# A change to a kernel

A Trainium2 kernel in raw Bass. Each change is traced through the code before it is run; then its result is given, and at the end why.

## The inputs

From the reference program:

~~~python
kernel_name = 'mk_cond_seq_d4_seqx_r8_60dc20'
~~~

The reference program's inputs, by name, type and shape:

~~~text
x: float32 [32, 32, 128]
cond_1024: float32 [32, 128]
L0_cond_ln_g: float32 [128]
L0_cond_ln_b: float32 [128]
L0_cond_Wg: float32 [128, 128]
L0_cond_bg: float32 [128]
L0_cond_Wb: float32 [128, 128]
L0_cond_bb: float32 [128]
L0_cond_Wqkv: float32 [384, 128]
L0_cond_bqkv: float32 [384]
L0_cond_Wp: float32 [128, 128]
L0_cond_bp: float32 [128]
L0_cond_W1: float32 [512, 128]
L0_cond_b1: float32 [512]
L0_cond_W2: float32 [128, 512]
L0_cond_b2: float32 [128]
L1_cond_ln_g: float32 [128]
L1_cond_ln_b: float32 [128]
L1_cond_W1: float32 [128, 128]
L1_cond_b1: float32 [128]
L1_cond_W2: float32 [128, 4096]
L1_cond_b2: float32 [4096]
L2_cond_g1: float32 [1]
L2_cond_g2: float32 [1]
L2_cond_gq: float32 [1]
L2_cond_gk: float32 [1]
L2_cond_Wqkv: float32 [384, 128]
L2_cond_bqkv: float32 [384]
L2_cond_Wproj: float32 [128, 128]
L2_cond_bproj: float32 [128]
L2_cond_Wfc1: float32 [512, 128]
L2_cond_bfc1: float32 [512]
L2_cond_Wfc2: float32 [128, 512]
L2_cond_bfc2: float32 [128]
L2_cond_Wada: float32 [768, 128]
L2_cond_bada: float32 [768]
L3_cond_W_ada: float32 [128, 128]
L3_cond_b_ada: float32 [128]
L3_cond_ln1_g: float32 [128]
L3_cond_ln1_b: float32 [128]
L3_cond_Wqkv: float32 [3072, 128]
L3_cond_qn_g: float32 [64]
L3_cond_qn_b: float32 [64]
L3_cond_kn_g: float32 [64]
L3_cond_kn_b: float32 [64]
L3_cond_Wout: float32 [128, 1024]
L3_cond_mlp_g: float32 [128]
L3_cond_mlp_b: float32 [128]
L3_cond_Wgate: float32 [8, 128]
L3_cond_fc1s: float32 [8, 512, 128]
L3_cond_b1s: float32 [8, 512]
L3_cond_fc2s: float32 [8, 128, 512]
L3_cond_b2s: float32 [8, 128]
~~~

## The kernel

This version passes the check below. Parts that the changes do not touch are left out, as marked.

~~~python
import math
from contextlib import ExitStack
import numpy as np
import concourse.bass as bass
from concourse import mybir
F32 = mybir.dt.float32
BF16 = mybir.dt.bfloat16
I32 = mybir.dt.int32
ALU = mybir.AluOpType
ACT = mybir.ActivationFunctionType
AX_X = mybir.AxisListType.X
P = 128
B, N, D = 32, 32, 128
TOK = B * N
HALF = TOK // 2
NT = TOK // P
TH = NT // 2
BT = P // N
BH = B // 2
NH, HD = 16, 8
NG = 4
VW = HD + 1
RANK = 8
FF = 512
NC = FF // P
HA = 6
FILL = 3
BETWEEN = 9
STEPS0 = BETWEEN + 1
STEPS2 = 7
H3, HD3 = 16, 64
C3 = H3 * HD3 // P
W3 = H3 * HD3
E = 8
CAP = TOK // E
TE = NT * E
EPS = 1e-5
EPS_N = 1e-12
LN_SCALE = 2.0 ** 24
DIG = 8
NCAND = P // E
XW = D + E
VEC = ["l0_bg", "l0_bb", "l0_lng", "l0_lnb", "l0_bq", "l0_bk", "l0_bv", "l0_bp",
# ... lines 44 to 48 left out
VCOL = {n: i for i, n in enumerate(VEC)}
NV = len(VEC)
def build(nc, xT, condT, vec, w0, consts, w1, w2, w3, wm1, wm2, b1s, b2s, l1b2, cands, tril, out):
    ctx = ExitStack()
    with ctx:
        def sb(name, cols, dt=F32, parts=P):
            return ctx.enter_context(nc.sbuf_tensor(name, [parts, cols], dt))
        sems = {}
        def sem(name):
            if name not in sems:
                sems[name] = ctx.enter_context(nc.semaphore(name))
            return sems[name]
        PS = ctx.enter_context(nc.psum_tensor("PS", [P, 8, 512], F32))
        XA = sb("XA", TOK)
        XB = sb("XB", TOK)
        CD = sb("CD", P)
        V = sb("V", NV)
        W0 = sb("W0", 6 * P)
        CO = sb("CO", 5 * P + BH + NH)
        W1 = sb("W1", P + 4 * RANK * P)
        W1B = sb("W1B", 4 * RANK)
        W2 = sb("W2", 3 * P + P + FF + FF + 6 * P)
        W3S = sb("W3S", P + 3 * W3 + W3 + E)
        FC1 = W1[:, P:P + E * FF]
        FC2 = sb("FC2", E * FF)
        B1 = sb("B1", E * NC)
        B2 = sb("B2", E * P)
        CU = sb("CU", DIG, I32)
        TRI = sb("TRI", 2 * TE + P)
        ident = CO[:, 0:P]
        centre = CO[:, P:2 * P]
        mean_m = CO[:, 2 * P:3 * P]
        mean8 = CO[:, 3 * P:4 * P]
        iota1 = CO[:, 4 * P:5 * P]
        bmask = CO[:, 5 * P:5 * P + BH]
        hmask = CO[:, 5 * P + BH:5 * P + BH + NH]
        def vcol(name, a=0, b=P):
            return V[a:b, VCOL[name]:VCOL[name] + 1]
        WK = sb("WK", 4 * TOK)
        T_, SQ, RS, HN = (WK[:, i * TOK:(i + 1) * TOK] for i in range(4))
        QT = sb("QT", TOK)
        AR1 = sb("AR1", 8 * TOK)
        AR2 = sb("AR2", 8 * TOK)
        KBD = AR1[:, 0:2 * NH * P].rearrange("p (b h n) -> p b h n", b=2, h=NH)
        HID = AR1[:, 4 * TOK:8 * TOK].rearrange("p (c n) -> p c n", c=NC)
        QK3 = AR1[:, 4 * TOK:8 * TOK].rearrange("p (b s c n) -> p b s c n", b=2, s=2, c=C3)
        VBD = AR2[:, 0:NT * NH * BT * VW].rearrange("p (t h b d) -> p t h b d", t=NT, h=NH, b=BT)
        V3 = AR2[:, 5 * TOK:5 * TOK + 3 * W3].rearrange("p (b n) -> p b n", b=3)
        PTB = sb("PTB", 2 * H3 * P)
        PTB3 = PTB[:, :].rearrange("p (b h n) -> p b h n", b=2, h=H3)
        EX = sb("EX", 2 * 512)
        EXB = EX[:, :].rearrange("p (b n) -> p b n", b=2)
        PT = sb("PT", 2 * 512)
        PTt = PT[:, :].rearrange("p (b n) -> p b n", b=2)
        MX = sb("MX", 2 * NH)
        REC = sb("REC", 2 * NH)
        ON = sb("ON", P)
        OA = sb("OA", TOK)
        O3 = OA[:, :].rearrange("p (c n) -> p c n", c=C3)
        ST = sb("ST", 4 * 2 * H3)
        EPSC = sb("EPSC", 4)
        CN = sb("CN", 6 * P)
        HC = sb("HC", P)
        GG = sb("GG", B)
        GB = sb("GB", B)
        GM = sb("GM", B)
        AW = sb("AW", 4 * B * RANK)
        AW4 = AW[:, :].rearrange("p (w b r) -> p w b r", w=4, b=B)
        BTT = sb("BTT", 4 * P)
        SC = sb("SC", P)
        ADA = sb("ADA", 6 * B)
        ADA6 = ADA[:, :].rearrange("p (s b) -> p s b", s=6)
        SH3 = sb("SH3", B)
        BP = sb("BP", 4)
        WPC = sb("WPC", P)
        KM = sb("KM", 1)
        IDLE = sb("IDLE", 512, BF16)
        SQ3 = AR1[:, 0:TOK], AR1[:, TOK:2 * TOK]
        QK3N = AR1[:, 2 * TOK:3 * TOK], AR1[:, 3 * TOK:4 * TOK]
        XT = PT[:, :].rearrange("p (t d) -> p t d", t=NT)
        XN = HN.rearrange("p (t d) -> p t d", t=NT)
        RX = T_.rearrange("p (t d) -> p t d", t=NT)
        HS = EX[:, :]
        GT = sb("GT", TE)
        LG = sb("LG", TE)
        G16 = PTB[:, 0:TOK]
        JK = PTB[:, TOK:TOK + TOK // 2].bitcast(BF16)
        GE = QT[0:TE, 0:6 * P]
        ONE = QT[0:TE, 6 * P:7 * P]
        SM = sb("SM", TE)
        CT = sb("CT", 8)
        CI = sb("CI", 4, I32)
        MS = sb("MS", 80)
        PRED = sb("PRED", 2, BF16)
        CB = sb("CB", 3 * P, BF16)
        OHB = AR1[:, 0:4 * TOK].bitcast(BF16).rearrange("p (t e n) -> p t e n", t=NT, e=E)
        OTB = AR2[:, 0:4 * TOK].bitcast(BF16).rearrange("p (e t n) -> p e t n", e=E, t=NT)
        XS = AR1[:, 4 * TOK:4 * TOK + 3 * NT * XW // 2].bitcast(BF16).rearrange("p (w t n) -> p w t n", w=3, t=NT)
        GR = AR1[:, 6 * TOK:6 * TOK + E * XW].rearrange("p (e n) -> p e n", e=E)
        YS = AR2[:, 4 * TOK:4 * TOK + 3 * TOK // 2].bitcast(BF16).rearrange("p (w e n) -> p w e n", w=3, e=E)
        YF = RS.rearrange("p (e n) -> p e n", e=E)
        YR = SQ.rearrange("p (e n) -> p e n", e=E)
        XG = OA[:, :]
        def gates(hf):
            return GT[:, hf * TH * E:(hf + 1) * TH * E].rearrange("p (t e) -> p t e", e=E).unsqueeze(2).broadcast_to([P, TH, NCAND, E])
        def gx(hf):
            return RS[:, hf * HALF:(hf + 1) * HALF].rearrange("p (t c e) -> p t c e", c=NCAND, e=E)
        OUT = XB[:, :]
        def half(ap, hf):
            return ap[:, hf * HALF:(hf + 1) * HALF]
        def bview(ap):
            return ap.rearrange("p (b n) -> p b n", b=BH)
        def bb(ap, hf):
            return ap[:, hf * BH:(hf + 1) * BH].unsqueeze(2).broadcast_to([P, BH, N])
        def bank(i):
            return PS[:, i, :]
        def tail_banks(a, hf):
            return [(bank(0), bank(1)), (bank(2), bank(3)), (bank(6), bank(7))][hf * (1 + a)]
        def ms_bank(k, hf):
            return bank(2 + hf) if k == 0 else tail_banks(k // 3, hf)[k == 3]
        def centred_bank(k, hf):
            return bank(hf) if k == 0 else tail_banks(k // 3, hf)[1]
        def av_out(n):
            return PS[:, 6 + n % 2, 0:BT * NG * VW].rearrange("p (b g d) -> p b g d", b=BT, g=NG)
        ATT_START = (0, TH + FILL + BETWEEN)
        TAIL_START = tuple(a + TH + FILL for a in ATT_START)
        STEPS = TAIL_START[1] + TH + STEPS2
        START3 = STEPS - 5
        def tiles_at(step, lag):
            for a, start in enumerate(ATT_START):
                if 0 <= step - start - lag < NT:
                    return [NT * a + step - start - lag]
            return []
        def tails_at(step):
            r = []
            for a, steps in enumerate((STEPS0, STEPS2)):
                for hf in ((1, 0) if step < TAIL_START[a] + TH + 2 else (0, 1)):
                    j = step - TAIL_START[a] - TH * hf
                    if 0 <= j < steps:
                        r.append((a, hf, j))
            return r
        block = ctx.enter_context(nc.Block())
        @block.sync
        def _(sp):
            sp.dma_start(XA[:, :], xT).then_inc(sem("ld_x"), 16)
            sp.dma_start(CD[:, :], condT).then_inc(sem("ld_first"), 16)
            sp.dma_start(V[:, :], vec).then_inc(sem("ld_first"), 16)
            sp.dma_start(W0[:, :], w0).then_inc(sem("ld_w0"), 16)
            sp.dma_start(W1[:, 0:P], w1[:, 0:P]).then_inc(sem("ld_w1h"), 16)
            sp.dma_start(W2[:, :], w2).then_inc(sem("ld_w2"), 16)
# ... lines 199 to 213 left out
        def _(pool):
            nc.gpsimd.memset(IDLE[:, :], 0.0).then_inc(sem("idle_set"), 1)
            nc.gpsimd.memset(EPSC[:, 0:1], EPS).then_inc(sem("eps_set"), 1)
            nc.gpsimd.memset(EPSC[:, 1:2], 0.5 * math.log(LN_SCALE)).then_inc(sem("eps_set"), 1)
            nc.gpsimd.memset(EPSC[:, 2:3], 0.0).then_inc(sem("eps_set"), 1)
            nc.gpsimd.memset(AR2[:, 0:NT * NH * BT * VW], 0.0).then_inc(sem("vbd_zero"), 1)
            pool.wait_ge(sem("vbd_zero"), 1)
            for b in range(BT):
                nc.gpsimd.memset(VBD[32 * b:32 * b + 32, :, :, b, HD:VW].rearrange("p t h d -> p (t h) d"), 1.0).then_inc(sem("vbd_ones"), 1)
                pool.wait_ge(sem("vbd_ones"), b + 1)
            pool.wait_ge(sem("ld_co"), 16)
            for n in range(2 * NT):
                for hf in range(2):
                    if n == NT:
                        pool.wait_ge(sem("h1"), hf + 1)
                        nc.gpsimd.tensor_tensor(bview(half(HN, hf)), bview(half(XB, hf)), bb(GB, hf), ALU.add).then_inc(sem("h1_shift"), 1)
                hf = n % NT // TH
                pool.wait_ge(sem("k_sb"), 2 * (n // NT) + hf + 1)
                if n >= 2:
                    pool.wait_ge(sem("scores"), n - 1)
                c = n % NT * P
                nc.gpsimd.tensor_tensor(KBD[:, n % 2, HA:NH, :], SQ[:, c:c + P].unsqueeze(1).broadcast_to([P, NH - HA, P]),
                                        hmask[:, HA:NH].unsqueeze(2).broadcast_to([P, NH - HA, P]), ALU.mult).then_inc(sem("kbd_p"), 1)
            nc.gpsimd.memset(PTB[:, :], 0.0).then_inc(sem("ptb_zero"), 1)
            g = nc.gpsimd
            def split(src, rest, parts, tag, n):
                if len(parts) == 3:
                    g.tensor_copy(parts[0], src).then_inc(sem(tag + "_a"), 1)
                    pool.wait_ge(sem(tag + "_a"), n)
                g.tensor_tensor(rest, src, parts[0], ALU.subtract).then_inc(sem(tag + "_b"), 1)
                pool.wait_ge(sem(tag + "_b"), n)
                g.tensor_copy(parts[-2], rest).then_inc(sem(tag + "_c"), 1)
                pool.wait_ge(sem(tag + "_c"), n)
                return g.tensor_tensor(parts[-1], rest, parts[-2], ALU.subtract)
            pool.wait_ge(sem("gate"), 1)
# ... lines 249 to 253 left out
            for e in range(E):
                pool.wait_ge(sem("yw"), 2 * e + 2)
                g.tensor_tensor(YF[:, e, :], YR[:, e, :], YS[:, 0, e, :], ALU.subtract).then_inc(sem("yr"), 1)
                pool.wait_ge(sem("yr"), e + 1)
                g.tensor_copy(YS[:, 1, e, :], YF[:, e, :]).then_inc(sem("ym"), 1)
                pool.wait_ge(sem("ym"), e + 1)
                g.tensor_tensor(YS[:, 2, e, :], YF[:, e, :], YS[:, 1, e, :], ALU.subtract).then_inc(sem("ys"), 1)
        @block.tensor
        def _(pe):
            mm = pe.matmul
            def keep_busy(n, b_):
                for _ in range(n):
                    mm(bank(b_), IDLE[:, 0:P], IDLE[:, :], start=True, stop=True)
            def conditioning():
                pe.wait_ge(sem("ld_w0"), 16)
                mm(PS[:, 4, 0:P], W0[:, 0:P], CD[:, :], start=True, stop=True)
                mm(PS[:, 4, P:2 * P], W0[:, P:2 * P], CD[:, :], start=True, stop=True).then_inc(sem("c_gb"), 1)
            def hidden_conditioning():
                pe.wait_ge(sem("c_ln"), 1)
                pe.wait_ge(sem("ld_w1h"), 16)
                mm(PS[:, 7, 2 * P:3 * P], W1[:, 0:P], CN[:, 4 * P:5 * P], start=True, stop=True).then_inc(sem("c_h"), 1)
            def later_conditioning(s):
                if s == 0:
# ... lines 277 to 286 left out
                    mm(PS[:, 1, 3 * P:3 * P + 1], W0[:, 5 * P:6 * P], vcol("l0_bv"), start=True, stop=True)
                    mm(PS[:, 1, 3 * P + 1:3 * P + 2], W2[:, 3 * P:4 * P], vcol("l2_bv"), start=True, stop=True).then_inc(sem("c_bv"), 1)
                elif s <= 4:
                    w = s - 1
# ... lines 291 to 299 left out
                    m.then_inc(sem("w_low"), 1)
                elif s == 5:
                    pe.wait_ge(sem("low_sb"), 4)
                    mm(PS[:, 3, 0:1], centre, BP[:, 0:1], start=True, stop=True).then_inc(sem("c_bc"), 1)
                    for i, w in enumerate((1, 3)):
                        for hf in range(2):
                            m = pe.transpose(PS[:, 2, (2 * i + hf) * P:(2 * i + hf + 1) * P],
                                             AW[:, (w * 2 + hf) * P:(w * 2 + hf + 1) * P], ident)
                    m.then_inc(sem("low_t"), 1)
            def scores(n):
                c = n % NT * P
                pe.wait_ge(sem("q_sb"), n // TH + 1)
                pe.wait_ge(sem("kbd_a"), n + 1)
                pe.wait_ge(sem("kbd_p"), n + 1)
                if n >= 2:
                    pe.wait_ge(sem("shifted"), n - 1)
                for b in range(BT):
                    m = mm(PS[32 * b:32 * b + 32, 4 + n % 2, :], QT[:, c + 32 * b:c + 32 * b + 32],
                           KBD[:, n % 2, :, 32 * b:32 * b + 32], start=True, stop=True)
                m.then_inc(sem("scores"), 1)
            def weighted_values(n):
                pe.wait_ge(sem("pt"), n + 1)
                pe.wait_ge(sem("vbd"), 4 * (n // TH + 1))
                if n >= 2:
                    pe.wait_ge(sem("normed"), n - 1)
                for g in range(NG):
                    for hh in range(NG):
                        h = NG * g + hh
                        m = mm(av_out(n)[32 * hh:32 * hh + 32, :, g, :], PTt[:, n % 2, h * 32:h * 32 + 32],
                               VBD[:, n % NT, h, :, :], start=True, stop=True)
                m.then_inc(sem("av"), 1)
            def tail0(hf, j):
                p, q = tail_banks(0, hf)
                if j == 0:
                    pe.wait_ge(sem("low_tsb"), 2)
                    pe.wait_ge(sem("wpc"), 1)
                    mm(q, centre, half(XA, hf), start=True, stop=False)
                    pe.wait_ge(sem("oT"), TH * (hf + 1))
                    mm(q, WPC[:, :], half(OA, hf), start=False, stop=True).then_inc(sem("centred"), 1)
                    mm(p, W0[:, 5 * P:6 * P], half(OA, hf), start=True, stop=True).then_inc(sem("proj"), 1)
                elif j == 1:
                    pe.wait_ge(sem("h1"), hf + 1)
                    pe.wait_ge(sem("squared"), 2 + hf + 1)
                    mm(p, mean_m, half(SQ, hf), start=True, stop=True).then_inc(sem("meansq"), 1)
                elif j == 2:
                    pe.wait_ge(sem("x_done"), hf + 1)
# ... lines 346 to 358 left out
                elif j == 6:
                    pe.wait_ge(sem("squared"), 4 + hf + 1)
                    mm(p, mean_m, half(SQ, hf), start=True, stop=True).then_inc(sem("meansq"), 1)
                elif j == 7:
                    pe.wait_ge(sem("hn"), 2 + hf + 1)
                    mm(p, W2[:, 0:P], half(HN, hf), start=True, stop=True).then_inc(sem("q_ps"), 1)
                    mm(q, W2[:, P:2 * P], half(HN, hf), start=True, stop=True).then_inc(sem("k_ps"), 1)
                elif j == 8:
                    pe.wait_ge(sem("qb"), hf + 1)
                    pe.wait_ge(sem("q_sq"), hf + 1)
                    mm(p, mean8, half(SQ, hf), start=True, stop=True).then_inc(sem("q_ms"), 1)
                    pe.wait_ge(sem("kb"), hf + 1)
                    pe.wait_ge(sem("k_sq"), hf + 1)
# ... lines 372 to 375 left out
            def values(a, hf, Wt, b):
                for i in range(TH):
                    t = hf * TH + i
                    m = mm(PS[:, b, i * P:(i + 1) * P], HN[:, t * P:(t + 1) * P], Wt[:, 2 * P:3 * P], start=True, stop=True)
                m.then_inc(sem("v_ps"), 1)
            def tail2(hf, j):
                p, q = tail_banks(1, hf)
                if j == 0:
                    pe.wait_ge(sem("oT"), NT + TH * (hf + 1))
                    mm(p, W2[:, 3 * P:4 * P], half(OA, hf), start=True, stop=True).then_inc(sem("proj"), 1)
                elif j == 1:
                    pe.wait_ge(sem("squared"), 6 + hf + 1)
                    mm(q, mean_m, half(SQ, hf), start=True, stop=True).then_inc(sem("meansq"), 1)
                elif j in (2, 3):
                    pe.wait_ge(sem("hn"), 4 + hf + 1)
# ... lines 391 to 406 left out
                elif j == 6:
                    pe.wait_ge(sem("squared"), 8 + hf + 1)
                    mm(p, mean_m, half(SQ, hf), start=True, stop=True).then_inc(sem("meansq"), 1)
            pe.wait_ge(sem("idle_set"), 1)
            keep_busy(14, 6)
            pe.wait_ge(sem("ld_co"), 16)
            pe.wait_ge(sem("ld_x"), 16)
            for hf in range(2):
                mm(bank(hf), centre, half(XA, hf), start=True, stop=True).then_inc(sem("centred"), 1)
            pe.wait_ge(sem("ld_first"), 32)
            mm(PS[:, 7, 0:P], centre, CD[:, :], start=True, stop=True).then_inc(sem("c_cen"), 1)
            for hf in range(2):
                pe.wait_ge(sem("squared"), hf + 1)
                mm(bank(2 + hf), mean_m, half(SQ, hf), start=True, stop=True).then_inc(sem("meansq"), 1)
                if hf == 0:
                    conditioning()
            pe.wait_ge(sem("c_sq"), 1)
            mm(PS[:, 7, P:2 * P], mean_m, CN[:, 0:P], start=True, stop=True).then_inc(sem("c_var"), 1)
            keep_busy(10, 6)
            for hf in range(2):
                pe.wait_ge(sem("hn"), hf + 1)
                mm(bank(4 + hf), W0[:, 2 * P:3 * P], half(HN, hf), start=True, stop=True).then_inc(sem("q_ps"), 1)
                if hf == 1:
                    pe.wait_ge(sem("c_gelu"), 1)
                mm(bank(6 + hf), W0[:, 3 * P:4 * P], half(HN, hf), start=True, stop=True).then_inc(sem("k_ps"), 1)
                values(0, hf, W0[:, 2 * P:5 * P], 2 + hf)
                if hf == 0:
                    hidden_conditioning()
            def early(step):
                for n in tiles_at(step, 0):
                    scores(n)
                for n in tiles_at(step, 2):
                    weighted_values(n)
                later_conditioning(step)
                for a, hf, j in tails_at(step):
                    (tail2 if a else tail0)(hf, j)
            for step in range(START3):
# ... lines 444 to 449 left out
            def queries(t):
                pe.wait_ge(sem("hn"), 6 + (1 if t < TH else 2))
                if t >= 1:
                    pe.wait_ge(sem("q3n"), t)
                for i in range(2):
                    m = mm(bank(i), HN[:, t * P:(t + 1) * P], WQ3[:, i * 512:(i + 1) * 512], start=True, stop=True)
                m.then_inc(sem("q3"), 1)
            def keys(t):
                if t >= 1:
                    pe.wait_ge(sem("k3n"), t)
                for i in range(2):
                    m = mm(bank(2 + i), HN[:, t * P:(t + 1) * P], WK3[:, i * 512:(i + 1) * 512], start=True, stop=True)
                m.then_inc(sem("k3"), 1)
            def values3(t):
                if t >= 1:
                    pe.wait_ge(sem("k3t"), 2 * t)
                for i in range(2):
                    m = mm(bank(4 + i), HN[:, t * P:(t + 1) * P], WV3[:, i * 512:(i + 1) * 512], start=True, stop=True)
                m.then_inc(sem("v3"), 1)
            def turn(t, src, ready, n_ready, free, n_free, done):
                pe.wait_ge(sem(ready), n_ready)
                for k in range(2):
                    pe.wait_ge(sem(free), n_free[k])
                    for c in range(4 * k, 4 * k + 4):
                        m = pe.transpose(PS[:, 4 + k, (c % 4) * P:(c % 4 + 1) * P], src[:, c * P:(c + 1) * P], ident)
                    m.then_inc(sem(done), 1)
# ... lines 476 to 508 left out
            def out3(t):
                pe.wait_ge(sem("o3"), 2 * t + 2)
                for c in range(C3):
                    m = mm(PS[:, 7, 256:256 + P], WO3[:, c * P:(c + 1) * P], O3[:, c, :], start=(c == 0), stop=(c == C3 - 1))
                m.then_inc(sem("out3"), 1)
            def tail(t):
                pe.wait_ge(sem("x3"), t + 1)
                mm(PS[:, 6, 256:256 + E], XA[:, t * P:(t + 1) * P], W3S[:, P + 4 * W3:P + 4 * W3 + E], start=True, stop=True)
                pe.transpose(PS[:, 6, 384:512], XA[:, t * P:(t + 1) * P], ident).then_inc(sem("tail"), 1)
# ... lines 518 to 623 left out
        def _(act):
            A = nc.scalar.activation
            eps, half_ln, zero = (EPSC[:, i:i + 1] for i in range(3))
            ln_done = [0]
            def rsqrt(out_, in_, w_in, n_in, scale, bias, out_bias, tag, n):
                act.wait_ge(sem(w_in), n_in)
                ln_done[0] += 1
                A(out_, in_, ACT.Ln, bias=bias, scale=scale).then_inc(sem("ln_done"), 1)
                act.wait_ge(sem("ln_done"), ln_done[0])
                A(out_, out_, ACT.Exp, bias=out_bias, scale=-0.5).then_inc(sem(tag), 1)
            def norm_sq(k, hf):
                act.wait_ge(sem("centred"), {0: 0, 1: 2, 4: 4}[k] + hf + 1)
                A(half(SQ, hf), centred_bank(k, hf), ACT.Square).then_inc(sem("squared"), 1)
            def norm_sq_of(x, hf, w, n_w):
                act.wait_ge(sem(w), n_w)
                A(half(SQ, hf), half(x, hf), ACT.Square).then_inc(sem("squared"), 1)
            def norm_rs(k, hf):
                n = 2 * k + hf + 1
                if k in (2, 3):
                    rsqrt(half(RS, hf), half(RS, hf), "floored", 2 * (k - 2) + hf + 1, LN_SCALE, zero, half_ln, "rstd", n)
                else:
                    rsqrt(half(RS, hf), ms_bank(k, hf), "meansq", n, 1.0, eps, zero, "rstd", n)
            def exp_rows(n):
                act.wait_ge(sem("shifted"), n + 1)
                A(EXB[:, n % 2, :], EXB[:, n % 2, :], ACT.Exp).then_inc(sem("exped"), 1)
            def masked_keys(n):
                act.wait_ge(sem("k_sb"), n // TH + 1)
                if n >= 2:
                    act.wait_ge(sem("scores"), n - 1)
                c = n % NT * P
                for h in range(HA):
                    m = A(KBD[:, n % 2, h, :], SQ[:, c:c + P], ACT.Identity, scale=hmask[:, h:h + 1])
                m.then_inc(sem("kbd_a"), 1)
            def values_out(a, hf, b_):
                act.wait_ge(sem("v_ps"), 2 * a + hf + 1)
                for b in range(BT):
                    r = slice(32 * b, 32 * b + 32)
                    A(VBD[r, hf * TH:(hf + 1) * TH, :, b, 0:HD],
                      PS[r, b_, :].rearrange("p (t h d) -> p t h d", t=TH, h=NH), ACT.Identity).then_inc(sem("vbd"), 1)
            def tail0(hf, j):
                p, q = tail_banks(0, hf)
                if j == 0:
                    act.wait_ge(sem("bias_centred"), 1)
                    act.wait_ge(sem("centred"), 2 + hf + 1)
                    A(half(SQ, hf), q, ACT.Square, bias=BP[:, 2:3]).then_inc(sem("squared"), 1)
                elif j == 1:
                    norm_rs(1, hf)
# ... lines 671 to 676 left out
                elif j == 5:
                    act.wait_ge(sem("y4"), hf + 1)
                    A(half(SQ, hf), q, ACT.Square).then_inc(sem("squared"), 1)
                elif j == 6:
                    norm_rs(2, hf)
                elif j == 7:
                    act.wait_ge(sem("q_ps"), 2 + hf + 1)
                    A(half(SQ, hf), p, ACT.Square, bias=vcol("l2_bq")).then_inc(sem("q_sq"), 1)
                    A(half(QT, hf), p, ACT.Identity, bias=vcol("l2_bq")).then_inc(sem("qb"), 1)
                    act.wait_ge(sem("k_ps"), 2 + hf + 1)
                    A(half(XB, hf), q, ACT.Square, bias=vcol("l2_bk")).then_inc(sem("k_sq"), 1)
                    A(half(T_, hf), q, ACT.Identity, bias=vcol("l2_bk")).then_inc(sem("kb"), 1)
                elif j == 8:
                    rsqrt(half(RS, hf), half(RS, hf), "q_floor", hf + 1, LN_SCALE, zero, half_ln, "q_rs", hf + 1)
# ... lines 691 to 693 left out
            def tail2(hf, j):
# ... lines 695 to 701 left out
                elif j in (2, 3):
                    for c in ((0, 1) if j == 2 else (2, 3)):
                        act.wait_ge(sem("fc1_ps"), NC * hf + c + 1)
                        A(half(HID[:, c, :], hf), p if c % 2 == 0 else q, ACT.Gelu_apprx_tanh,
                          bias=vcol(f"l2_bfc1_{c}")).then_inc(sem("hid"), 1)
                    if j == 3:
                        nc.scalar.preload_act_table_set("natural_log_exp_and_others")
                elif j == 5:
                    norm_sq(4, hf)
                elif j == 6:
                    norm_rs(4, hf)
            nc.scalar.dma_start(CO[:, :], consts).then_inc(sem("ld_co"), 16)
            nc.scalar.preload_act_table_set("natural_log_exp_and_others")
            act.wait_ge(sem("eps_set"), 3)
            norm_sq(0, 0)
            norm_sq(0, 1)
            act.wait_ge(sem("c_cen"), 1)
            A(CN[:, 0:P], PS[:, 7, 0:P], ACT.Square).then_inc(sem("c_sq"), 1)
            norm_rs(0, 0)
            A(CN[:, 5 * P:6 * P], CD[:, :], ACT.Exp, scale=-1.0).then_inc(sem("c_exp"), 1)
            rsqrt(CN[:, P:2 * P], PS[:, 7, P:2 * P], "c_var", 1, 1.0, eps, zero, "c_rs", 1)
            norm_rs(0, 1)
            act.wait_ge(sem("ld_first"), 32)
            act.wait_ge(sem("c_h"), 1)
            A(HC[:, :], PS[:, 7, 2 * P:3 * P], ACT.Gelu, bias=vcol("l1_b1")).then_inc(sem("c_gelu"), 1)
            nc.scalar.preload_act_table_set("natural_log_exp_and_others")
            for hf in range(2):
                act.wait_ge(sem("k_ps"), hf + 1)
                A(half(SQ, hf), bank(6 + hf), ACT.Identity, bias=vcol("l0_bk")).then_inc(sem("k_sb"), 1)
                act.wait_ge(sem("q_ps"), hf + 1)
                A(half(QT, hf), bank(4 + hf), ACT.Identity, bias=vcol("l0_bq")).then_inc(sem("q_sb"), 1)
                if hf == 0:
                    masked_keys(0)
            act.wait_ge(sem("vbd_ones"), BT)
            masked_keys(1)
            def early(step):
                for n in tiles_at(step, -1):
                    if n == 1:
                        continue
                    if n < NT or n % TH:
                        masked_keys(n)
                for n in tiles_at(step, 0):
                    exp_rows(n)
                if step < 2:
                    values_out(0, step, 2 + step)
                if step == 5:
                    act.wait_ge(sem("low_t"), 1)
                    for i in range(2):
                        A(BTT[:, i * 256:(i + 1) * 256], PS[:, 2, i * 256:(i + 1) * 256], ACT.Identity).then_inc(sem("low_tsb"), 1)
                for a, hf, j in tails_at(step):
                    (tail2 if a else tail0)(hf, j)
                for n in tiles_at(step, -1):
                    if n >= NT and n % TH == 0:
                        masked_keys(n)
            for step in range(START3):
                early(step)
            st = [ST[:, i * H3:(i + 1) * H3] for i in range(4)]
            def square3(t, s, nm):
                act.wait_ge(sem(nm), t + 1)
                if t >= 1:
                    act.wait_ge(sem(nm + "sum"), t)
                A(SQ3[s].rearrange("p (k n) -> p k n", k=2), PS[:, 2 * s:2 * s + 2, :], ACT.Square).then_inc(sem(nm + "sq"), 1)
            def turned3(t, s, g, b_, nm, ks=(0, 1)):
                for k in ks:
                    act.wait_ge(sem(nm + "p"), 2 * t + k + 1)
                    A(QK3[:, t % 2, s, 4 * k:4 * k + 4, :].rearrange("p c n -> p (c n)"), bank(4 + k),
                      ACT.Identity, bias=vcol(b_), scale=vcol(g)).then_inc(sem(nm), 1)
            def exp3(t):
                act.wait_ge(sem("shifted3"), t + 1)
                A(EXB[:, 0, :], EXB[:, 0, :], ACT.Exp, scale=1.0 / math.sqrt(HD3)).then_inc(sem("exped3"), 1)
            def out3(t, rnd):
                act.wait_ge(sem("av3"), 2 * t + rnd + 1)
                if t >= 1:
                    act.wait_ge(sem("out3"), t)
                A(O3[:, 4 * rnd:4 * rnd + 4, :].rearrange("p (k c) n -> p k (c n)", k=2), PS[:, 6:8, 256:512],
                  ACT.Identity).then_inc(sem("o3"), 1)
            def rs3(t, s, nm):
                rsqrt(st[2 + s], st[s], nm + "sum", t + 1, 1.0 / HD3, eps, zero, nm + "rs", t + 1)
            def values3(t):
                act.wait_ge(sem("v3"), t + 1)
                if t >= 3:
                    act.wait_ge(sem("av3"), 2 * (t - 2))
                A(V3[:, t % 3, :].rearrange("p (k n) -> p k n", k=2), PS[:, 4:6, :], ACT.Identity).then_inc(sem("v3s"), 1)
            for step in range(START3, STEPS):
                early(step)
# ... lines 787 to 821 left out
            act.wait_ge(sem("gate_x"), 1)
            A(gx(1), gates(1), ACT.Identity).then_inc(sem("gate_x"), 1)
            act.wait_ge(sem("gate_t"), 1)
            A(G16.rearrange("p (k n) -> p k n", k=2), PS[:, 0:2, :], ACT.Identity).then_inc(sem("g16"), 1)
            act.wait_ge(sem("m_nb"), 1)
            for t in range(NT):
                A(XN[:, t, :], XT[:, t, :], ACT.Identity, bias=MS[:, 48 + t:49 + t], scale=MS[:, 40 + t:41 + t]).then_inc(sem("xn"), 1)
            for s in range(E + 1):
                if s < E:
                    e = s
                    act.wait_ge(sem("gathered"), e + 1)
                    A(GR[:, e, :], PS[:, 0, 0:XW], ACT.Identity).then_inc(sem("gr"), 1)
                if s >= 1:
                    e = s - 1
# ... lines 836 to 838 left out
                if s < E:
                    e = s
                    act.wait_ge(sem("xgt"), e + 1)
                    A(XG[:, e * P:(e + 1) * P], PS[:, 2, 0:P], ACT.Identity, bias=vcol("l3_mb"),
                      scale=vcol("l3_mg")).then_inc(sem("xg"), 1)
                    act.wait_ge(sem("ot_ps"), e + 1)
                    A(OTB[:, e, :, :].rearrange("p t n -> p (t n)"), PS[:, 1, :].bitcast(BF16), ACT.Identity).then_inc(sem("ot"), 1)
        @block.vector
        def _(dve):
            v = nc.vector
            TT, TS, STT = v.tensor_tensor, v.tensor_scalar, v.scalar_tensor_tensor
            done = [0]
            def then(ins):
                done[0] += 1
                ins.then_inc(sem("dve_step"), 1)
                dve.wait_ge(sem("dve_step"), done[0])
            def centred_times(k, hf):
                dve.wait_ge(sem("rstd"), 2 * k + hf + 1)
                then(TT(half(T_, hf), centred_bank(k, hf), half(RS, hf), ALU.mult))
# ... lines 858 to 862 left out
            then(TS(GB[:, :], PS[:, 4, P:P + B], vcol("l0_bb"), None, ALU.add))
            TS(GG[:, :], GM[:, :], vcol("l0_lng"), None, ALU.mult).then_inc(sem("c_gb_used"), 1)
            then(STT(GB[:, :], GM[:, :], vcol("l0_lnb"), GB[:, :], ALU.mult, ALU.add))
            for hf in range(2):
                centred_times(0, hf)
                then(TT(bview(half(T_, hf)), bview(half(T_, hf)), bb(GG, hf), ALU.mult))
                TT(bview(half(HN, hf)), bview(half(T_, hf)), bb(GB, hf), ALU.add).then_inc(sem("hn"), 1)
                if hf == 0:
                    dve.wait_ge(sem("c_rs"), 1)
                    then(TT(CN[:, 4 * P:5 * P], PS[:, 7, 0:P], CN[:, P:2 * P], ALU.mult))
                    TS(CN[:, 4 * P:5 * P], CN[:, 4 * P:5 * P], vcol("l1_lng"), vcol("l1_lnb"), ALU.mult, ALU.add).then_inc(sem("c_ln"), 1)
            dve.wait_ge(sem("c_exp"), 1)
            then(TS(CN[:, 5 * P:6 * P], CN[:, 5 * P:6 * P], 1.0, None, ALU.add))
            then(v.reciprocal(CN[:, 5 * P:6 * P], CN[:, 5 * P:6 * P]))
            TT(SC[:, :], CD[:, :], CN[:, 5 * P:6 * P], ALU.mult).then_inc(sem("c_silu"), 1)
            def later_conditioning(s):
# ... lines 879 to 892 left out
                elif s <= 4:
                    w = s - 1
                    dve.wait_ge(sem("w_low"), w + 1)
                    TT(AW4[:, w, :, :].rearrange("p b r -> p r b"),
                       PS[:, (2, 3, 0, 1)[w], 0:RANK * B].rearrange("p (r b) -> p r b", r=RANK),
                       W1B[:, w * RANK:(w + 1) * RANK].unsqueeze(2).broadcast_to([P, RANK, B]), ALU.add).then_inc(sem("low_sb"), 1)
                elif s == 6:
                    dve.wait_ge(sem("c_bc"), 1)
                    v.tensor_copy(BP[:, 2:3], PS[:, 3, 0:1]).then_inc(sem("bias_centred"), 1)
                    dve.wait_ge(sem("bias_centred"), 1)
            def shift(n):
                dve.wait_ge(sem("scores"), n + 1)
                sc = PS[:, 4 + n % 2, :].rearrange("p (h n) -> p h n", n=N)
                mx = MX[:, (n % 2) * NH:(n % 2 + 1) * NH]
                then(v.tensor_reduce(mx, sc, AX_X, ALU.max))
                TT(EXB[:, n % 2, :].rearrange("p (h n) -> p h n", n=N), sc, mx.unsqueeze(2).broadcast_to([P, NH, N]),
                   ALU.subtract).then_inc(sem("shifted"), 1)
            def turn(n):
                dve.wait_ge(sem("exped"), n + 1)
                if n >= 2:
                    dve.wait_ge(sem("av"), n - 1)
                v.transpose(PTt[:, n % 2, :], EXB[:, n % 2, :]).then_inc(sem("pt"), 1)
            def normalised(n):
                dve.wait_ge(sem("av"), n + 1)
                rec = REC[:, (n % 2) * NH:(n % 2 + 1) * NH].rearrange("p (b g) -> p b g", b=BT)
                then(v.reciprocal(rec, av_out(n)[:, :, :, HD]))
                STT(ON[:, :].rearrange("p (b g d) -> p b g d", b=BT, g=NG), av_out(n)[:, :, :, 0:HD],
                    1.0 if n >= NT else 1.0 / math.sqrt(D), rec.unsqueeze(3).broadcast_to([P, BT, NG, HD]),
                    ALU.mult, ALU.mult).then_inc(sem("normed"), 1)
                dve.wait_ge(sem("normed"), n + 1)
                v.transpose(OA[:, n % NT * P:(n % NT + 1) * P], ON[:, :]).then_inc(sem("oT"), 1)
            FLOOR = EPS_N * EPS_N
            def floor_norm(k, hf):
                dve.wait_ge(sem("meansq"), 2 * k + hf + 1)
                TS(half(RS, hf), ms_bank(k, hf), FLOOR / D, None, ALU.max).then_inc(sem("floored"), 1)
            def scaled_by(hf, x, scale):
                then(TT(bview(half(HN, hf)), bview(half(x, hf)), bb(ADA6[:, scale, :], hf), ALU.mult))
            def modulate(k, hf, shift_):
                dve.wait_ge(sem("rstd"), 2 * k + hf + 1)
                then(TT(half(HN, hf), half(HN, hf), half(RS, hf), ALU.mult))
                TT(bview(half(HN, hf)), bview(half(HN, hf)), bb(ADA6[:, shift_, :], hf), ALU.add).then_inc(sem("hn"), 1)
            mk = bmask.unsqueeze(2).broadcast_to([P, BH, N])
            def tail0_first(hf, j):
                p, q = tail_banks(0, hf)
                if j == 6:
                    floor_norm(2, hf)
                elif j == 8:
                    dve.wait_ge(sem("q_ms"), hf + 1)
                    TS(half(RS, hf), p, FLOOR / HD, None, ALU.max).then_inc(sem("q_floor"), 1)
                    dve.wait_ge(sem("k_ms"), hf + 1)
                    TS(half(XB, hf), q, FLOOR / HD, None, ALU.max).then_inc(sem("k_floor"), 1)
            def tail0(hf, j):
                p, q = tail_banks(0, hf)
# ... lines 946 to 950 left out
                elif j == 1:
                    dve.wait_ge(sem("rstd"), 2 + hf + 1)
                    then(TT(half(T_, hf), half(T_, hf), half(RS, hf), ALU.mult))
                    dve.wait_ge(sem("h1_shift"), hf + 1)
                    TT(half(XB, hf), half(HN, hf), half(T_, hf), ALU.add).then_inc(sem("x_done"), 1)
                elif j == 2:
                    dve.wait_ge(sem("y1"), hf + 1)
# ... lines 958 to 967 left out
                elif j == 8:
                    dve.wait_ge(sem("q_rs"), hf + 1)
                    STT(half(QT, hf), half(QT, hf), KM[:, :], half(RS, hf), ALU.mult, ALU.mult).then_inc(sem("q_sb"), 1)
                    dve.wait_ge(sem("k_rs"), hf + 1)
                    TT(half(SQ, hf), half(T_, hf), half(XB, hf), ALU.mult).then_inc(sem("k_sb"), 1)
            def tail2_first(hf, j):
                if j == 1:
                    floor_norm(3, hf)
# ... lines 976 to 992 left out
            def centre_weights3(s):
                dve.wait_ge(sem("ld_w3"), 16)
                w = W3S[:, P + s * W3:P + (s + 1) * W3].rearrange("p (h d) -> p h d", h=H3)
                mean = ST[:, s * H3:(s + 1) * H3]
                then(v.tensor_reduce(mean, w, AX_X, ALU.add))
                then(TS(mean, mean, 1.0 / HD3, None, ALU.mult))
                TT(w, w, mean.unsqueeze(2).broadcast_to([P, H3, HD3]), ALU.subtract).then_inc(sem("w3c"), 1)
# ... lines 1000 to 1004 left out
            def early(step):
                for n in tiles_at(step, 0):
                    shift(n)
                for a, hf, j in tails_at(step):
                    (tail2_first if a else tail0_first)(hf, j)
                for n in tiles_at(step, 1):
                    turn(n)
                for n in tiles_at(step, 3):
                    normalised(n)
                for a, hf, j in tails_at(step):
                    (tail2 if a else tail0)(hf, j)
                later_conditioning(step)
                if step == 1:
                    centre_weights3(1)
# ... lines 1019 to 1021 left out
            def summed(s, nm, t):
                dve.wait_ge(sem(nm + "sq"), t + 1)
                v.tensor_reduce(st[s], SQ3[s].rearrange("p (h d) -> p h d", h=H3), AX_X, ALU.add).then_inc(sem(nm + "sum"), 1)
            def scaled(s, nm, t):
                dve.wait_ge(sem(nm + "rs"), t + 1)
                if t >= 1:
                    dve.wait_ge(sem(nm + "tp"), 2 * t)
                TT(QK3N[s].rearrange("p (h d) -> p h d", h=H3),
                   PS[:, 2 * s:2 * s + 2, :].rearrange("p k (h d) -> p (k h) d", d=HD3),
                   st[2 + s].unsqueeze(2).broadcast_to([P, H3, HD3]), ALU.mult).then_inc(sem(nm + "n"), 1)
# ... lines 1032 to 1034 left out
            def shift3(t):
                dve.wait_ge(sem("scores3"), t + 1)
                sc = PS[:, 6:8, 0:256].rearrange("p u (c n) -> p u c n", c=C3)
                then(v.tensor_reduce(MX[:, 0:H3], sc, AX_X, ALU.max))
                TT(ex4, sc, MX[:, 0:H3].rearrange("p (u c) -> p u c", u=2).unsqueeze(3).broadcast_to([P, 2, C3, N]),
                   ALU.subtract).then_inc(sem("shifted3"), 1)
            def sums3(t):
                dve.wait_ge(sem("exped3"), t + 1)
                then(v.tensor_reduce(rec3, ex3, AX_X, ALU.add))
                then(v.reciprocal(rec3, rec3))
            def normalise(t):
                if t >= 1:
                    dve.wait_ge(sem("pt3"), t)
                then(TT(EXB[:, 1, :].rearrange("p (h n) -> p h n", h=H3), ex3,
                        rec3.unsqueeze(2).broadcast_to([P, H3, N]), ALU.mult))
            def turn_p(t):
                if t >= 2:
                    dve.wait_ge(sem("av3"), 2 * t - 2)
                for b in range(BT):
                    r = slice(32 * b, 32 * b + 32)
                    m = v.transpose(PTB3[r, t % 2, :, r].rearrange("p (c u) n -> p u c n", u=2),
                                    EXB[r, 1, :].rearrange("p (u c n) -> p u c n", u=2, c=C3))
                m.then_inc(sem("pt3"), 1)
            def resid3(t):
                dve.wait_ge(sem("out3"), t + 1)
                TT(XA[:, t * P:(t + 1) * P], PS[:, 7, 256:256 + P], XB[:, t * P:(t + 1) * P], ALU.add).then_inc(sem("x3"), 1)
            def tail(t):
                dve.wait_ge(sem("tail"), t + 1)
                v.tensor_copy(LG[:, t * E:(t + 1) * E], PS[:, 6, 256:256 + E])
                v.tensor_copy(XT[:, t, :], PS[:, 6, 384:512]).then_inc(sem("tail_read"), 1)
                dve.wait_ge(sem("tail_read"), t + 1)
                then(v.bn_stats(CN[:, 6 * t:6 * t + 6], XT[:, t, :]))
                v.bn_aggr(MS[:, 8 + 2 * t:10 + 2 * t], CN[:, 6 * t:6 * t + 6]).then_inc(sem("mv"), 1)
# ... lines 1068 to 1143 left out
            def onehot(e):
                for t in range(NT):
                    m = TS(OHB[:, t, e, :], CB[:, P:2 * P], SM[:, t * E + e:t * E + e + 1], None, ALU.is_equal)
                m.then_inc(sem("onehot"), 1)
            onehot(0)
            onehot(1)
            for s in range(E + 1):
                if s < E:
# ... lines 1152 to 1155 left out
                    TT(HS[:, (e % 2) * FF:(e % 2 + 1) * FF].rearrange("p (c n) -> p c n", c=NC),
                       bank(3 + e % 2).rearrange("p (c n) -> p c n", c=NC),
                       B1[:, e * NC:(e + 1) * NC].unsqueeze(2).broadcast_to([P, NC, P]), ALU.add).then_inc(sem("e_b1"), 1)
                    if e + 2 < E:
                        onehot(e + 2)
                if s >= 1:
# ... lines 1162 to 1165 left out
                    gate = GR[:, e, P + e:P + e + 1]
                    TS(YS[:, 0, e, :], YF[:, e, :], gate, None, ALU.mult).then_inc(sem("yw"), 1)
                    TS(YR[:, e, :], YF[:, e, :], gate, None, ALU.mult).then_inc(sem("yw"), 1)
            for t in range(NT):
                dve.wait_ge(sem("scattered"), 2 * (E - 1) + 1 + t // 4)
                TT(OUT[:, t * P:(t + 1) * P], PS[:, 6 + t // 4, (t % 4) * P:(t % 4 + 1) * P], XT[:, t, :],
                   ALU.add).then_inc(sem("out_tile"), 1)
def _pack(inp):
# ... lines 1174 to 1179 left out
    ones = np.ones(P, f)
    def rows(w):
        return w.reshape(NG, NG, HD, -1).transpose(1, 0, 2, 3).reshape(w.shape)
    wqkv0 = L0["Wqkv"].reshape(NH * HD, 3, D)
    bqkv0 = L0["bqkv"].reshape(NH * HD, 3)
    feat = lambda b: rows(b.reshape(P, 1)).reshape(P)
    col = {
# ... lines 1187 to 1194 left out
        "l3_qg": np.tile(L3["qn_g"], 2), "l3_qb": np.tile(L3["qn_b"], 2),
        "l3_kg": np.tile(L3["kn_g"], 2), "l3_kb": np.tile(L3["kn_b"], 2),
        "l3_mg": L3["mlp_g"], "l3_mb": L3["mlp_b"],
    }
    for c in range(NC):
        col[f"l2_bfc1_{c}"] = L2["bfc1"][c * P:(c + 1) * P]
    for s in range(6):
        col[f"l2_bada_{s}"] = L2["bada"][s * P:(s + 1) * P]
    part = np.arange(P)
    vec = np.stack([col[n] for n in VEC], axis=1)
    eye = np.eye(P, dtype=f)
    j8 = (part[:, None] // HD == part[None, :] // HD).astype(f) / f(HD)
    hm = (part[:, None] // HD == np.arange(NH)[None, :]).astype(f)
    bm = (part[:, None] // RANK == np.arange(BH)[None, :]).astype(f)
    consts = np.concatenate([eye, eye - f(1 / P), np.full((P, P), 1 / P, f), j8,
                             np.broadcast_to(np.arange(1, P + 1, dtype=f), (P, P)), bm, hm], axis=1)
    cond = np.concatenate([a["cond_1024"].T, np.zeros((D, P - B), f)], axis=1)
    w0 = np.concatenate([L0["Wg"].T, L0["Wb"].T, wqkv0[:, 0].T, wqkv0[:, 1].T, wqkv0[:, 2].T, rows(L0["Wp"].T)], axis=1)
    w1 = np.concatenate([L1["W1"], L1["W2"].reshape(P, 4, D, RANK).transpose(0, 1, 3, 2).reshape(P, -1)], axis=1)
    l1b2 = L1["b2"].reshape(4, D, RANK).transpose(1, 0, 2).reshape(P, -1)
    w2 = np.concatenate([L2["Wqkv"].T, rows(L2["Wproj"].T), L2["Wfc1"].T,
                         L2["Wfc2"].T.reshape(NC, P, P).transpose(1, 0, 2).reshape(P, -1), L2["Wada"].T], axis=1)
    w3 = np.concatenate([L3["W_ada"].T, L3["Wqkv"].T,
                         L3["Wout"].T.reshape(C3, P, P).transpose(1, 0, 2).reshape(P, -1), L3["Wgate"].T], axis=1)
    wm1 = L3["fc1s"].transpose(2, 0, 1).reshape(P, -1)
# ... lines 1220 to 1227 left out
    before = same & (te[:, None] // E < te[None, :] // E)
# ... lines 1229 to 1235 left out
def kernel(**inputs):
# ... lines 1237 to 1240 left out
    for name, a in _pack(inputs).items():
        a = np.ascontiguousarray(a)
        arrays[f"in_{name}"] = a
        args.append(nc.dram_tensor(f"in_{name}", a.shape, mybir.dt.from_np(a.dtype), kind="ExternalInput").ap())
    args.append(nc.dram_tensor("out_0", (TOK, D), F32, kind="ExternalOutput").ap())
# ... lines 1246 to 1249 left out
~~~

## The check

Each version is built for the chip and then run in the instruction-level simulator with its race detector on. The run must end, and the outputs must be finite and agree with the reference within bounds. A version can fail by a data race, a semaphore race, a deadlock, NaN or inf, wrong values, a read of memory that it has not written, or a refusal by the build. The simulator fills memory that was never written with NaN and refuses most reads of bytes that still belong to an earlier tile.

## Change 1, to the kernel above

~~~diff
--- before.py
+++ after.py
@@ -23,7 +23,8 @@
 RANK = 8
 FF = 512
 NC = FF // P
-HA = 6
+RG = 2
+HR = NH // RG
 FILL = 3
 BETWEEN = 9
 STEPS0 = BETWEEN + 1
@@ -64,7 +65,7 @@
         CD = sb("CD", P)
         V = sb("V", NV)
         W0 = sb("W0", 6 * P)
-        CO = sb("CO", 5 * P + BH + NH)
+        CO = sb("CO", 5 * P + BH + HR)
         W1 = sb("W1", P + 4 * RANK * P)
         W1B = sb("W1B", 4 * RANK)
         W2 = sb("W2", 3 * P + P + FF + FF + 6 * P)
@@ -81,7 +82,7 @@
         mean8 = CO[:, 3 * P:4 * P]
         iota1 = CO[:, 4 * P:5 * P]
         bmask = CO[:, 5 * P:5 * P + BH]
-        hmask = CO[:, 5 * P + BH:5 * P + BH + NH]
+        hmask = CO[:, 5 * P + BH:5 * P + BH + HR]
         def vcol(name, a=0, b=P):
             return V[a:b, VCOL[name]:VCOL[name] + 1]
         WK = sb("WK", 4 * TOK)
@@ -89,7 +90,7 @@
         QT = sb("QT", TOK)
         AR1 = sb("AR1", 8 * TOK)
         AR2 = sb("AR2", 8 * TOK)
-        KBD = AR1[:, 0:2 * NH * P].rearrange("p (b h n) -> p b h n", b=2, h=NH)
+        KBD = AR1[:, 0:2 * HR * P].rearrange("p (b h n) -> p b h n", b=2, h=HR)
         HID = AR1[:, 4 * TOK:8 * TOK].rearrange("p (c n) -> p c n", c=NC)
         QK3 = AR1[:, 4 * TOK:8 * TOK].rearrange("p (b s c n) -> p b s c n", b=2, s=2, c=C3)
         VBD = AR2[:, 0:NT * NH * BT * VW].rearrange("p (t h b d) -> p t h b d", t=NT, h=NH, b=BT)
@@ -232,8 +233,8 @@
                 if n >= 2:
                     pool.wait_ge(sem("scores"), n - 1)
                 c = n % NT * P
-                nc.gpsimd.tensor_tensor(KBD[:, n % 2, HA:NH, :], SQ[:, c:c + P].unsqueeze(1).broadcast_to([P, NH - HA, P]),
-                                        hmask[:, HA:NH].unsqueeze(2).broadcast_to([P, NH - HA, P]), ALU.mult).then_inc(sem("kbd_p"), 1)
+                nc.gpsimd.tensor_tensor(KBD[:, n % 2, :, :], SQ[:, c:c + P].unsqueeze(1).broadcast_to([P, HR, P]),
+                                        hmask.unsqueeze(2).broadcast_to([P, HR, P]), ALU.mult).then_inc(sem("kbd"), 1)
             nc.gpsimd.memset(PTB[:, :], 0.0).then_inc(sem("ptb_zero"), 1)
             g = nc.gpsimd
             def split(src, rest, parts, tag, n):
@@ -309,19 +310,22 @@
             def scores(n):
                 c = n % NT * P
                 pe.wait_ge(sem("q_sb"), n // TH + 1)
-                pe.wait_ge(sem("kbd_a"), n + 1)
-                pe.wait_ge(sem("kbd_p"), n + 1)
-                if n >= 2:
-                    pe.wait_ge(sem("shifted"), n - 1)
+                pe.wait_ge(sem("kbd"), n + 1)
+                if n >= 1:
+                    pe.wait_ge(sem("shifted"), n)
                 for b in range(BT):
-                    m = mm(PS[32 * b:32 * b + 32, 4 + n % 2, :], QT[:, c + 32 * b:c + 32 * b + 32],
-                           KBD[:, n % 2, :, 32 * b:32 * b + 32], start=True, stop=True)
+                    for r in range(RG):
+                        rows = slice(r * P // RG, (r + 1) * P // RG)
+                        m = mm(PS[32 * b:32 * b + 32, 4 + r, 0:HR * N], QT[rows, c + 32 * b:c + 32 * b + 32],
+                               KBD[rows, n % 2, :, 32 * b:32 * b + 32], start=True, stop=True)
                 m.then_inc(sem("scores"), 1)
             def weighted_values(n):
                 pe.wait_ge(sem("pt"), n + 1)
                 pe.wait_ge(sem("vbd"), 4 * (n // TH + 1))
                 if n >= 2:
                     pe.wait_ge(sem("normed"), n - 1)
+                else:
+                    pe.wait_ge(sem("q_sb"), 2)
                 for g in range(NG):
                     for hh in range(NG):
                         h = NG * g + hh
@@ -425,10 +429,10 @@
             keep_busy(10, 6)
             for hf in range(2):
                 pe.wait_ge(sem("hn"), hf + 1)
-                mm(bank(4 + hf), W0[:, 2 * P:3 * P], half(HN, hf), start=True, stop=True).then_inc(sem("q_ps"), 1)
+                mm(bank(4 + 2 * hf), W0[:, 2 * P:3 * P], half(HN, hf), start=True, stop=True).then_inc(sem("q_ps"), 1)
                 if hf == 1:
                     pe.wait_ge(sem("c_gelu"), 1)
-                mm(bank(6 + hf), W0[:, 3 * P:4 * P], half(HN, hf), start=True, stop=True).then_inc(sem("k_ps"), 1)
+                mm(bank(5 + 2 * hf), W0[:, 3 * P:4 * P], half(HN, hf), start=True, stop=True).then_inc(sem("k_ps"), 1)
                 values(0, hf, W0[:, 2 * P:5 * P], 2 + hf)
                 if hf == 0:
                     hidden_conditioning()
@@ -646,14 +650,6 @@
             def exp_rows(n):
                 act.wait_ge(sem("shifted"), n + 1)
                 A(EXB[:, n % 2, :], EXB[:, n % 2, :], ACT.Exp).then_inc(sem("exped"), 1)
-            def masked_keys(n):
-                act.wait_ge(sem("k_sb"), n // TH + 1)
-                if n >= 2:
-                    act.wait_ge(sem("scores"), n - 1)
-                c = n % NT * P
-                for h in range(HA):
-                    m = A(KBD[:, n % 2, h, :], SQ[:, c:c + P], ACT.Identity, scale=hmask[:, h:h + 1])
-                m.then_inc(sem("kbd_a"), 1)
             def values_out(a, hf, b_):
                 act.wait_ge(sem("v_ps"), 2 * a + hf + 1)
                 for b in range(BT):
@@ -727,19 +723,11 @@
             nc.scalar.preload_act_table_set("natural_log_exp_and_others")
             for hf in range(2):
                 act.wait_ge(sem("k_ps"), hf + 1)
-                A(half(SQ, hf), bank(6 + hf), ACT.Identity, bias=vcol("l0_bk")).then_inc(sem("k_sb"), 1)
+                A(half(SQ, hf), bank(5 + 2 * hf), ACT.Identity, bias=vcol("l0_bk")).then_inc(sem("k_sb"), 1)
                 act.wait_ge(sem("q_ps"), hf + 1)
-                A(half(QT, hf), bank(4 + hf), ACT.Identity, bias=vcol("l0_bq")).then_inc(sem("q_sb"), 1)
-                if hf == 0:
-                    masked_keys(0)
+                A(half(QT, hf), bank(4 + 2 * hf), ACT.Identity, bias=vcol("l0_bq")).then_inc(sem("q_sb"), 1)
             act.wait_ge(sem("vbd_ones"), BT)
-            masked_keys(1)
             def early(step):
-                for n in tiles_at(step, -1):
-                    if n == 1:
-                        continue
-                    if n < NT or n % TH:
-                        masked_keys(n)
                 for n in tiles_at(step, 0):
                     exp_rows(n)
                 if step < 2:
@@ -750,9 +738,6 @@
                         A(BTT[:, i * 256:(i + 1) * 256], PS[:, 2, i * 256:(i + 1) * 256], ACT.Identity).then_inc(sem("low_tsb"), 1)
                 for a, hf, j in tails_at(step):
                     (tail2 if a else tail0)(hf, j)
-                for n in tiles_at(step, -1):
-                    if n >= NT and n % TH == 0:
-                        masked_keys(n)
             for step in range(START3):
                 early(step)
             st = [ST[:, i * H3:(i + 1) * H3] for i in range(4)]
@@ -902,11 +887,11 @@
                     dve.wait_ge(sem("bias_centred"), 1)
             def shift(n):
                 dve.wait_ge(sem("scores"), n + 1)
-                sc = PS[:, 4 + n % 2, :].rearrange("p (h n) -> p h n", n=N)
+                sc = PS[:, 4:6, 0:HR * N].rearrange("p r (h n) -> p r h n", n=N)
                 mx = MX[:, (n % 2) * NH:(n % 2 + 1) * NH]
                 then(v.tensor_reduce(mx, sc, AX_X, ALU.max))
-                TT(EXB[:, n % 2, :].rearrange("p (h n) -> p h n", n=N), sc, mx.unsqueeze(2).broadcast_to([P, NH, N]),
-                   ALU.subtract).then_inc(sem("shifted"), 1)
+                TT(EXB[:, n % 2, :].rearrange("p (r h n) -> p r h n", r=RG, n=N), sc,
+                   mx.rearrange("p (r h) -> p r h", r=RG).unsqueeze(3).broadcast_to([P, RG, HR, N]), ALU.subtract).then_inc(sem("shifted"), 1)
             def turn(n):
                 dve.wait_ge(sem("exped"), n + 1)
                 if n >= 2:
@@ -1204,7 +1189,7 @@
     vec = np.stack([col[n] for n in VEC], axis=1)
     eye = np.eye(P, dtype=f)
     j8 = (part[:, None] // HD == part[None, :] // HD).astype(f) / f(HD)
-    hm = (part[:, None] // HD == np.arange(NH)[None, :]).astype(f)
+    hm = (part[:, None] // HD % HR == np.arange(HR)[None, :]).astype(f)
     bm = (part[:, None] // RANK == np.arange(BH)[None, :]).astype(f)
     consts = np.concatenate([eye, eye - f(1 / P), np.full((P, P), 1 / P, f), j8,
                              np.broadcast_to(np.arange(1, P + 1, dtype=f), (P, P)), bm, hm], axis=1)
~~~

### Trace

1. Hunks in order.
 - Constants: `HA` goes; `RG = 2` and `HR = 8` arrive.
 - `CO` and `hmask`: the last field shrinks from 16 to 8 columns.
 - `KBD`: AR1 columns 0:4096 become 0:2048, viewed (2, 8, 128).
 - Pool: one product over all 8 slots, semaphore `kbd` instead of `kbd_p`.
 - PE `scores`: waits `kbd` and `shifted >= n`; 8 matmuls, 64 rows each, into banks 4 and 5.
 - PE `weighted_values`: for n < 2 a wait `q_sb >= 2`.
 - PE projections: q in banks 4, 6 and k in banks 5, 7.
 - ACT: `masked_keys` and its calls go; the copies read the new banks.
 - DVE `shift`: 4-D view over banks 4:6.
 - `_pack`: `hm` becomes 8 columns, taken modulo 8.

2. Shapes. `CO` has 640 + 16 + 8 = 664 columns. `consts` concatenates five 128-wide fields, `bm` with 16 and `hm` with 8: 664. The load matches, and `hmask` is 656:664. SBUF use falls. Every printed use of `HA` is removed, and `HR = NH // RG` stands after `NH` is defined.

3. Does the arithmetic keep each head apart? `hm[p, h'] = (p // 8 % 8 == h')`. For p = 0..7 h' = 0; for p = 56..63 h' = 7; for p = 64..71 h' = 0 again. Matmul r = 0 contracts only partitions 0:64, so slot h' holds head h'. With r = 1 it contracts 64:128 and gives head 8 + h'. Output bank 4 + r, columns h' * 32 + key, 256 fp32, half a bank. `EXB` viewed (r h n) puts head 8r + h' at column 32 * (8r + h'), the old head order. `turn` and `weighted_values` index h * 32, so they see what they saw before.

4. Operand legality. `QT[rows, ...]` and `KBD[rows, ...]` both start at partition 0 or 64, and the output starts at 32b, all allowed tile positions. The Trainium skill's PSUM page warns that two row tiles must not write one bank at once. Here r = 0 always goes to bank 4 and r = 1 to bank 5, and the four b values within a bank share a row tile and use distinct quadrants. Each quadrant of each bank gets one `start=True` matmul per tile, so no accumulation is cut. The increment is on the last matmul, and the skill's TensorE page states that matmuls complete in program order, tiled ones included.

5. DVE forms. `tensor_reduce(mx, sc, AX_X, max)` takes [128, 2, 8, 32] into a flat [128, 16]; `shift3` does the same with `MX[:, 0:H3]`, and both hold 16 values per partition. The subtraction has operands [128, 2, 8, 32] on all sides; one tensor input is PSUM, the other SBUF. 512 / (2 * 32) = 8, so the `EXB` view resolves.

6. Score banks are no longer double-buffered: is a read overrun? `scores(1)` overwrites banks 4 and 5 that `shift(0)` reads. It waits `shifted >= 1`, put on the second reader of tile 0; the reduce before it was waited on by `then`. Middle, n = 8: waits 8, meaning tile 7 read. Last, n = 15: waits 15. ACT's `exp_rows` touches only `EXB`. Closed for every n.

7. Can that tighter wait deadlock? At PE step n, `scores(n)` needs DVE `shift(n-1)`, first in DVE step n-1, which needs `scores(n-1)` from the PE step before. DVE's earlier steps need only PE work of earlier steps as printed. Pool's product n waits `scores >= n - 1`, i.e. tile n-2, and `k_sb`: n = 0 needs 1, n = 4 needs 2, n = 8 needs 3, n = 12 needs 4. No cycle appears.

8. `KBD` slot reuse. Pool writes slot n % 2 after `scores >= n - 1`, when tile n-2 was read. For n = 2 that is 1, tile 0 done. PE reads after `kbd >= n + 1`. Pool alone writes all eight slots now, so no slot lacks a writer.

9. Banks at the start. q half 0 goes to bank 4, as before, after `hn >= 1`, which follows DVE's reads of the conditioning there. k half 0 goes to bank 5, with no earlier printed user. q half 1 goes to bank 6, where only `keep_busy` wrote, same engine. k half 1 stays in bank 7, after `c_gelu`. Then `scores(0)` overwrites bank 4 after `q_sb >= 1`, and bank 5 after `kbd >= 1`, which Pool gives only after `k_sb >= 1`, ACT's read of bank 5. Both closed.

10. `weighted_values(0)` writes bank 6, which ACT reads for q half 1. The new `q_sb >= 2` covers that. `weighted_values(1)` writes bank 7, read for k half 1; that ACT copy precedes the second `q_sb` copy in ACT's strict FIFO. `pt >= 2` also follows `exped >= 2`, later still on ACT. Closed.

11. Waits lost with `masked_keys`: `k_sb` and `scores` on ACT. Which later ACT writes leaned on them? Writes to SQ in `tail0` j = 0 wait `centred`, whose matmul follows `oT >= 4` (or 8), hence `scores` of those tiles, hence Pool's reads of that half of SQ. Writes to QT at j = 7 wait `q_ps`, issued on PE after the scores that read QT. The second pass's SQ is rewritten only in tail2, after `proj` and so `oT >= 12`; ACT's exact line is left out, but a projection's result is required. VBD writes wait `v_ps`, after the earlier reads on PE.

12. Stage 3 overlays. `SQ3` covers AR1 0:2048, the new `KBD`. ACT's square waits on q3 matmuls, issued on PE after `scores(15)`. `QK3N` at 2048:4096 no longer overlaps. `values3(0)` writes banks 4 and 5 from step 29 on; PE waited `pt >= 16`, past `shift(15)`.

13. Semaphores. `kbd` has one producer. `q_sb` is raised by ACT to 2 and by DVE afterwards; DVE's third increment needs the PE past tile 3's values, so the new wait for 2 is met only by ACT.

14. Left out: lines 444 to 449 of the PE loop, which may hold filler matmuls, and parts of tail0 and tail2. If a filler wrote bank 4 or 5 just after tile 7, it could now meet `shift(7)`. No printed line shows such a write, so nothing is concluded from it.

15. Weighing: no fault was found. The riskiest new access is `scores(n)` overwriting both banks in each step, closed by `pe.wait_ge(sem("shifted"), n)`; next is bank 6, closed by `pe.wait_ge(sem("q_sb"), 2)`. The forecast is a pass, with the unseen filler bank as the remaining doubt.

Verdict before the run: it passes the check (chance of passing: 84 in 100).

### Result

The version passed the check. It also gave the right result on a Trainium2 chip.

## Why change 1 passed

A near version failed with a data race:

~~~text
PsumBankConflict: PSUM bank conflict (core 0): PE WRITE(PS) and the earlier Activation READ(PS) both use PSUM bank 5, partitions 0-31, and nothing orders them: the earlier instruction is Activation instruction #16 and engine PE is only synchronized with Activation instructions through #14.
Prior Instruction I-2640 : ACT Activation wait:S[q_ps]>=2 out=[dt.float32@QT_set+512:[[1024, 128], [1, 512]]] in=[dt.float32@PS_set+2560:[[4096, 128], [1, 512]], dt.float32@V_set+4:[[39, 128], [1, 1]], 1, 0] func=ActivationFunctionType.Identity  update:S[q_sb]++1
[cut]
~~~

From that version to this one:

~~~diff
--- before.py
+++ after.py
@@ -325,4 +325,6 @@
                 if n >= 2:
                     pe.wait_ge(sem("normed"), n - 1)
+                else:
+                    pe.wait_ge(sem("q_sb"), 2)
                 for g in range(NG):
                     for hh in range(NG):
@@ -428,8 +430,8 @@
             for hf in range(2):
                 pe.wait_ge(sem("hn"), hf + 1)
-                mm(bank(4 + hf), W0[:, 2 * P:3 * P], half(HN, hf), start=True, stop=True).then_inc(sem("q_ps"), 1)
+                mm(bank(4 + 2 * hf), W0[:, 2 * P:3 * P], half(HN, hf), start=True, stop=True).then_inc(sem("q_ps"), 1)
                 if hf == 1:
                     pe.wait_ge(sem("c_gelu"), 1)
-                mm(bank(6 + hf), W0[:, 3 * P:4 * P], half(HN, hf), start=True, stop=True).then_inc(sem("k_ps"), 1)
+                mm(bank(5 + 2 * hf), W0[:, 3 * P:4 * P], half(HN, hf), start=True, stop=True).then_inc(sem("k_ps"), 1)
                 values(0, hf, W0[:, 2 * P:5 * P], 2 + hf)
                 if hf == 0:
@@ -722,7 +724,7 @@
             for hf in range(2):
                 act.wait_ge(sem("k_ps"), hf + 1)
-                A(half(SQ, hf), bank(6 + hf), ACT.Identity, bias=vcol("l0_bk")).then_inc(sem("k_sb"), 1)
+                A(half(SQ, hf), bank(5 + 2 * hf), ACT.Identity, bias=vcol("l0_bk")).then_inc(sem("k_sb"), 1)
                 act.wait_ge(sem("q_ps"), hf + 1)
-                A(half(QT, hf), bank(4 + hf), ACT.Identity, bias=vcol("l0_bq")).then_inc(sem("q_sb"), 1)
+                A(half(QT, hf), bank(4 + 2 * hf), ACT.Identity, bias=vcol("l0_bq")).then_inc(sem("q_sb"), 1)
             act.wait_ge(sem("vbd_ones"), BT)
             def early(step):
~~~

The easiest place to break is the start, where `scores(0)` now writes bank 5 as well as bank 4. The near version put q half 1 in `bank(4 + hf)`, bank 5. Its message names that pair: a PE write of bank 5 against Activation #16, the read that raises `q_sb` into `QT_set+512`. The PE writer is likely `scores(0)` with r = 1: it waits for `q_sb` 1 and `kbd` 1, and both can be met before that copy ends. In the kernel before the change, the first write over q half 1 in bank 5 was `scores(1)`, after `kbd_a` 2, which `masked_keys(1)` raised behind both copies on ACT.

This version puts k half 0 in bank 5 through `bank(5 + 2 * hf)`. ACT raises `k_sb` with that read, Pool waits for it before its first product, and PE waits `kbd >= 1`. q half 1 moves to bank 6, first overwritten by `weighted_values(0)`, where `pe.wait_ge(sem("q_sb"), 2)` covers the read. Bank 7's k copy stands earlier on ACT. Later tiles reuse both banks after `pe.wait_ge(sem("shifted"), n)`.

The rule that two engines on one bank and quadrant must be ordered is stated by the message and by the Trainium skill's PSUM page.

The trace in hindsight. The forecast was right. Step 9 decided it: `kbd >= 1` follows `k_sb >= 1`, ACT's read of bank 5, and `q_sb >= 1` covers bank 4. Step 10 closes banks 6 and 7, and step 6 the loss of double buffering.

One statement in step 7 is false as written: `scores(n)` stands in PE step n only for n below 8. `ATT_START` is (0, 16), so tiles 8 to 15 stand in step n + 8, and `shift(n-1)` for n = 8 is in DVE step 7. The order of the waits is the same, so the step's conclusion stands. 

Recounted: 664 columns in `CO`, 8 score matmuls per tile, `START3` = 34 - 5 = 29. Step 14 named the left-out PE loop lines; the simulator result settles that doubt as far as its detector sees, and the chip result was correct as well. Step 11 rested partly on left-out tail2 lines for the second-pass SQ and on the unseen call behind the later `v_ps`. Step 7 covered only the printed waits; the finished run settles the deadlock question.

To carry over. When a matmul is split so that its first tile writes a bank formerly touched only by the second, check who last read that bank and whether the first tile's own waits cover that read, above all where a removed block's semaphore used to cover it.
